# A change to a kernel

A Trainium2 kernel in raw Bass. Each change is traced through the code before it is run; then its result is given, and at the end why.

## The inputs

The reference program's inputs, by name, type and shape:

~~~text
L0_attn_y: float32 [8, 1024, 256]
L0_attn_Wq: float32 [1024, 256]
L0_attn_bq: float32 [1024]
L0_attn_Wk: float32 [1024, 256]
L0_attn_bk: float32 [1024]
L0_attn_Wv: float32 [1024, 256]
L0_attn_bv: float32 [1024]
L0_attn_Wo: float32 [256, 1024]
L0_attn_bo: float32 [256]
L0_ffn_router_w: float32 [64, 256]
L0_ffn_w_gate: float32 [64, 256, 192]
L0_ffn_w_up: float32 [64, 256, 192]
L0_ffn_w_down: float32 [64, 192, 256]
L0_ffn_ws_gate_up: float32 [256, 384]
L0_ffn_ws_down: float32 [192, 256]
~~~

## The kernel

This version passes the check below. Parts that the changes do not touch are left out, as marked.

~~~python
from contextlib import ExitStack
import concourse.bass as bass
from concourse import mybir
F32 = mybir.dt.float32
F32R = mybir.dt.float32r
BF16 = mybir.dt.bfloat16
U32 = mybir.dt.uint32
ALU = mybir.AluOpType
ACT = mybir.ActivationFunctionType
AX = mybir.AxisListType.X
P = 128
B, N, D = 8, 1024, 256
T = B * N
H, DK = 16, 64
HD = H * DK
PAIRS = H // 2
NP = B * PAIRS
E, TOPK, F, C = 64, 8, 192, 128
F2 = F - P
KD = D // P
TILES = T // P
KT = N // P
# ... lines 23 to 25 left out
HALF = 512
UNIT = 4
UNITS = TILES // UNIT
HIGH, LOW = 0, 1
DMA = 16
def alone(engine, met, *waits):
    waits = [(sem, v if isinstance(v, int) else engine.to_reg(v)) for sem, v in waits]
    engine.wait_ge(*met)
    for sem, value in waits:
        engine.wait_ge(sem, value)
def known(v, least):
    return isinstance(v, int) and v < least
def f32(ap):
    return ap.bitcast(F32)
def norm_stage(nc, ctx, io, keep):
    def sb(name, shape, dt=F32):
        return ctx.enter_context(nc.sbuf_tensor(name, shape, dt))
    def sem(name):
        return ctx.enter_context(nc.semaphore(name))
    psum, ident, masks = keep["psum"], keep["ident"], keep["masks"]
# ... lines 46 to 50 left out
    x_in = sb("x_in", [P, 2, UNIT, D])
# ... lines 52 to 125 left out
    x_v = io["x"].rearrange("(u t p) d -> u p t d", p=P, t=UNIT)
    rows_v = io["rows"][0:T, :].rearrange("(u t p) d -> u p t d", p=P, t=UNIT)
    moe_v = io["moe"][0:T, :].rearrange("(u t p) d -> u p t d", p=P, t=UNIT)
    block = ctx.enter_context(nc.Block())
    @block.sync
    def _(sp):
# ... lines 132 to 151 left out
        def unit(i, par, ahead):
            u = i * 2 + par
            if ahead:
                alone(sp, (x_loaded, DMA), (x_loaded, DMA * (u + 2)), (normed_ready, u + 1))
                sp.dma_start(x_in[:, par], x_v[bass.ds(u + 2, 1)].rearrange("o p t d -> (o p) t d")
                             ).then_inc(x_loaded, DMA)
            one = bass.ds(u, 1)
            def after(sem, per_unit, *wait):
                if known(u, 1):
                    sp.wait_ge(*wait)
                else:
                    alone(sp, (x_loaded, DMA), (sem, DMA * per_unit * u), wait)
            after(normed_stored, 1, normed_ready, u + 1)
            sp.dma_start(rows_v[one, :, :, 0:D].rearrange("o p t d -> (o p) t d"), normed[:, par]
                         ).then_inc(normed_stored, DMA)
            after(xt_stored, 4, xt_lows, u + 1)
            for part, tile in ((HIGH, xt_high), (LOW, xt_low)):
                for k in range(KD):
                    sp.dma_start(io["xt"][bass.ds(i, 1), :, part, k, par * HALF:(par + 1) * HALF]
                                 .rearrange("o p c -> (o p) c"), f32(tile[:, par, k, :])).then_inc(xt_stored, DMA)
            after(weight_stored, 1, weight_ready, u + 1)
            sp.dma_start(rows_v[one, :, :, D:ROW].rearrange("o p t d -> (o p) t d"), weight[:, par]
                         ).then_inc(weight_stored, DMA)
            for t in range(UNIT):
                if t == 0:
                    after(v_stored, UNIT, v_copied, (u * UNIT + t) * 2 + 2)
                else:
                    sp.wait_ge(v_copied, (u * UNIT + t) * 2 + 2)
                sp.dma_start(io["v"][bass.ds(i * PAIRS, PAIRS), :, par * UNIT + t, :].rearrange("h p c -> p h c"),
                             values[:, par, t, :].rearrange("p (h c) -> p h c", c=P)).then_inc(v_stored, DMA)
            after(shared_stored, 1, shared_ready, 2 * u + 2)
            sp.dma_start(moe_v[one].rearrange("o p t d -> (o p) t d"), shared[:, par]).then_inc(shared_stored, DMA)
# ... lines 184 to 209 left out
    def _(pool):
# ... lines 211 to 227 left out
        def unit(i, par, more):
            u = i * 2 + par
            pool.wait_ge(chosen_ready, u + 1)
            nc.gpsimd.tensor_copy(masks[:, bass.ds(u * UNIT, UNIT), :], chosen[:]).then_inc(mask_kept, 1)
            if more:
                power(u + 1)
                low_part(u + 1, 1 - par)
# ... lines 235 to 261 left out
    def _(act):
# ... lines 263 to 280 left out
        def unit(i, par, more, weights=None):
            u = i * 2 + par
            def values_out(lo, hi):
                for n in range(lo, hi):
                    act.wait_ge(v_filled, 8 * u + n + 1)
                    if n == 0 and not known(u, 2):
                        act.wait_ge(v_stored, DMA * UNIT * (u - 1))
                    nc.scalar.copy(values[:, par, n // 2, (n % 2) * HALF:(n % 2 + 1) * HALF],
                                   psum[:, 6 + n % 2, :]).then_inc(v_copied, 1)
            def one_plus_exp(c, rows):
                bank = down_ps if c else gate_ps
                act.wait_ge(gu_filled, 2 * u + c + 1)
                if not known(u, 1):
                    act.wait_ge(hidden_ready, 2 * (u - 1) + c + 1)
                nc.scalar.activation(exp_g[0:rows, c, :], bank[0:rows, :], ACT.Exp, scale=-1.0).then_inc(act_own, 1)
                act.wait_ge(act_own, 2 * u + c + 1)
                if c:
                    nc.scalar.copy(up_rest[:], bank[F2:P, :])
                nc.scalar.activation(exp_g[0:rows, c, :], exp_g[0:rows, c, :], ACT.Copy, bias=1.0
                                     ).then_inc(exp_g_ready, 1)
            one_plus_exp(0, P)
            values_out(0, 2)
            one_plus_exp(1, F2)
            values_out(2, 5)
            if more:
                copy_xt(u + 1, 1 - par)
            values_out(5, 8)
            if weights:
                weight_high(weights)
            if more:
                router_exp(u + 1)
            if not known(u, 2):
                act.wait_ge(shared_stored, DMA * (u - 1))
            for n in range(2):
                act.wait_ge(down_filled, 2 * u + n + 1)
                bank = up_ps if n else down_ps
                nc.scalar.copy(shared[:, par, 2 * n:2 * n + 2, :],
                               bank.rearrange("p (t d) -> p t d", d=D)).then_inc(shared_ready, 1)
# ... lines 319 to 330 left out
    def _(dve):
        NORM_LINKS, VEC = 7, 20
        def weight_low(n):
            part = wv if n == 0 else wqk
# ... lines 335 to 429 left out
    def _(pe):
# ... lines 431 to 471 left out
        def unit(i, par, more):
            u = i * 2 + par
            pe.wait_ge(xt_lows, u + 1)
            gate_up(u, par, 0)
            values_in(u, par, 0, 2)
            gate_up(u, par, 1)
            values_in(u, par, 2, 5)
            if more:
                transposes(u + 1, 1 - par)
            values_in(u, par, 5, 8)
            if more:
                route(u + 1, 1 - par)
            pe.wait_ge(hidden_ready, 2 * u + 2)
            if known(u, 1):
                pe.wait_ge(rest_zero, 2)
            for n in range(2):
                bank = up_ps if n else down_ps
                for t in range(2):
                    cols = slice((2 * n + t) * P, (2 * n + t + 1) * P)
                    nc.tensor.matmul(bank[:, t * D:(t + 1) * D], hidden0[:, cols], ws_d0[:],
                                     start=True, stop=False)
                    last = nc.tensor.matmul(bank[:, t * D:(t + 1) * D], hidden1[:, cols], ws_d1[:],
                                            start=False, stop=True)
                last.then_inc(down_filled, 1)
# ... lines 496 to 516 left out
SLOTS = 4
GROUP = KT // 2
RING = 3
SCORES = 4 * KT
SHUFFLES = 12
QUADS = 4 * SLOTS
# ... lines 523 to 535 left out
def run_steps(engine, step):
    for s, flags in HEAD:
        step(s, s % 2, flags)
    with engine.Fori(0, (LOOP1 - LOOP0) // 2) as i:
# ... lines 540 to 542 left out
        step(s, s % 2, flags)
def present(name, g, flags):
    fin, att, nxt, prj = flags
# ... lines 546 to 551 stand in the diff
    return j + (g >= 1) + (g >= 3)
SUM_PLACE = (25, 8)
def ring_before(s, place, fin):
    if place < RING:
        last = max(m for m in range(SCORES + 2) if m % RING == place)
        return "score", SCORES * (s - 1) + last - 2 + 1
    before = place - RING
# ... lines 559 to 576 left out
def load_weights_of(sp, io, keep, p, par):
# ... lines 578 to 580 left out
    sp.dma_start(keep["bias"][:, par, :], one(io["bqk"], hp, "p w", "(o p) w")).then_inc(keep["w_loaded"], DMA)
def attention_stage(nc, ctx, io, keep):
    def sb(name, shape, dt=F32):
        return ctx.enter_context(nc.sbuf_tensor(name, shape, dt))
    def sem(name):
        return ctx.enter_context(nc.semaphore(name))
    psum, ident = keep["psum"], keep["ident"]
    ring = [psum[:, b, :] for b in range(RING)]
    out_ps = psum[:, 3, :]
    work = psum[:, 4:8, :]
# ... lines 591 to 599 stand in the diff
    v_sb = sb("v_sb", [P, 2, KT, P])
    out_raw = sb("out_raw", [P, 2, HALF])
    sum_all = sb("sum_all", [P, 2, HALF])
    ones = sb("ones", [P, DK])
# ... lines 604 to 606 left out
    w_d0 = sb("w_d0", [P, 2, D])
    w_d1 = sb("w_d1", [P, 2, D])
# ... lines 609 to 613 left out
    x_et = sb("x_et", [P, KD, P])
    up_gate = sb("up_gate", [P, 3 * P])
    up_rest = sb("up_rest_e", [F2, P])
# ... lines 617 to 622 stand in the diff
    x_loaded, w_loaded = keep["x_loaded"], keep["w_loaded"]
    v_loaded = sem("v_loaded")
    pj_filled = sem("pj_filled")
    highs_ready = sem("highs_ready")
    lows_ready = sem("lows_ready")
    placed = sem("placed")
    quad_filled = sem("quad_filled")
    quad_reduced = sem("quad_reduced")
# ... lines 631 to 634 left out
    probs_ready = sem("probs_ready")
    pv_done = sem("pv_done")
    sums_added = sem("sums_added")
    sum_filled = sem("sum_filled")
    sum_copied = sem("sum_copied")
    recip_ready = sem("recip_ready")
    out_ready = sem("out_ready")
    out_stored = (sem("out_stored0"), sem("out_stored1"))
# ... lines 643 to 650 left out
    y_weighted = sem("y_weighted")
# ... lines 652 to 657 left out
    scattered = sem("scattered")
# ... lines 659 to 672 left out
    block = ctx.enter_context(nc.Block())
    @block.tensor
    def _(pe):
        def ring_free(s, place, fin):
            kind, count = ring_before(s, place, fin)
            if not known(count, 1):
                pe.wait_ge(*((probs_ready, at_most(count, SCORES * NP)) if kind == "score" else (sum_copied, count)))
        def score(s, par, fin, g, i, h):
# ... lines 681 to 684 left out
            if j == 0:
                if known(s, 1):
                    pe.wait_ge(ones_row, 1)
                pe.wait_ge(placed, DMA * SHUFFLES * (s + 1))
            keys = slice(kt * P, (kt + 1) * P)
            cols = slice(half * HALF, (half + 1) * HALF)
# ... lines 691 to 697 stand in the diff
            fin, att, nxt, prj = flags
            if q == 0:
                pe.wait_ge(highs_ready, 4 * (s + 2))
            if q % 2 == 0:
                if prj:
                    pe.wait_ge(lows_ready, 4 * (s + 2) + g + 1)
# ... lines 704 to 710 left out
                if att and g == 3:
                    pe.wait_ge(y_weighted, s + 1)
            if not known(QUADS * (s + 1) + 2 * q, 1):
                pe.wait_ge(quad_reduced, QUADS * (s + 1) + 2 * q)
            for part in range(2):
                for h in range(2):
# ... lines 717 to 719 left out
                    if part == 1:
                        last.then_inc(quad_filled, 1)
        def pv(p, par, gg):
            pe.wait_ge(probs_ready, SCORES * p + 8 * (gg + 1))
# ... lines 724 to 790 left out
        def head():
# ... lines 792 to 847 left out
            pe.wait_ge(quad_reduced, 2 * GROUP)
            nc.tensor.transpose(psum[:, 3, 0:P], merged[:, 0:P], ident[:]).then_inc(turn_filled[0], 1)
# ... lines 850 to 857 left out
            pe.wait_ge(lows_ready, 8)
        def step(s, par, flags):
            fin, att, nxt, prj = flags
            for g in range(SLOTS):
# ... lines 862 to 871 left out
                if g == 2 and att:
                    add_up(s, 0, fin)
                if g > 0 and att:
# ... lines 875 to 882 stand in the diff
            if name == "PJ":
                which, half = g % 2, g // 2
                if g == 0 and not known(s, 0):
                    act.wait_ge(placed, DMA * SHUFFLES * (s + 1))
                act.wait_ge(pj_filled, 4 * (s + 2) + g + 1)
                nc.scalar.activation(high[:, par, which, half * HALF:(half + 1) * HALF], work[:, 0, :],
                                     ACT.Identity, bias=bias[:, par, which:which + 1]).then_inc(highs_ready, 1)
            elif name == "XT":
                act.wait_ge(xt_filled, s + 1)
                nc.scalar.copy(x_et[:].rearrange("p k c -> p (k c)"), work[:, 1, 0:D]).then_inc(xt_copied, 1)
            elif name == "GU":
# ... lines 894 to 898 left out
                nc.scalar.copy(up_rest[:], work[F2:P, 1, 2 * P:3 * P]).then_inc(gate_ready, 1)
            elif name == "DN":
                act.wait_ge(dn_filled, s + 1)
                if not known(s, 2):
                    act.wait_ge(scattered, DMA * (s - 1))
                nc.scalar.activation(y_e[:, par, :], work[:, 1, 0:D], ACT.Copy, scale=x_e[:, par, bass.ds(s + D, 1)]
                                     ).then_inc(y_weighted, 1)
        def head():
            act.wait_ge(has_ones, 1)
            for n, part in enumerate(halves):
                mine = slice(n * E // 2, (n + 1) * E // 2)
                nc.scalar.copy(running[part, :], psum[halves[0], 2, mine]).then_inc(running_ready, 1)
                nc.scalar.copy(has[part, 1, :], psum[halves[1], 2, mine]).then_inc(running_ready, 1)
            def first_high(s, g, bank):
                which, half = g % 2, g // 2
                act.wait_ge(pj_filled, 4 * (s + 2) + g + 1)
                nc.scalar.activation(high[:, s % 2, which, half * HALF:(half + 1) * HALF], bank,
                                     ACT.Identity, bias=bias[:, s % 2, which:which + 1]).then_inc(highs_ready, 1)
# ... lines 917 to 922 left out
            for g in range(SLOTS):
                first_high(-1, g, psum[:, SECOND[g], :])
            act.wait_ge(rows_stored, DMA * 4)
        def exp(s, g, i, h):
            kt, j = GROUP * (g % 2) + i, 8 * g + 2 * i + h
            act.wait_ge(scores_ready, SCORES * s + j + 1)
            if h == 0:
                if i == 0 and not known(4 * s + g - 1, 1):
                    act.wait_ge(pv_done, 4 * s + g - 1)
                added = 14 * s + max(kt, 1) - (0 if g >= 2 else 7)
                if not known(added, 1):
# ... lines 934 to 939 stand in the diff
                act.wait_ge(out_ready, 2 * p - 1 + half)
            nc.scalar.copy(sum_all[:, half, :], ring[SUM_PLACE[half] % RING]).then_inc(sum_copied, 1)
        def step(s, par, flags):
            fin, att, nxt, prj = flags
            for g in range(SLOTS):
                for n in range(2 * GROUP):
                    if att:
# ... lines 947 to 958 stand in the diff
        nc.vector.memset(merged[:], 0.0).then_inc(set_up, 1)
        nc.vector.memset(hidden[:], 0.0).then_inc(set_up, 1)
        nc.vector.memset(w_d1[:], 0.0).then_inc(set_up, 1)
        nc.vector.memset(has[:, 0, :], 1.0).then_inc(has_ones, 1)
        def reduce(s, q):
            for h in range(2):
                dve.wait_ge(quad_filled, QUADS * (s + 1) + 2 * q + h + 1)
                col = 2 * GROUP * (q // GROUP) + GROUP * h + q % GROUP
                nc.vector.tensor_reduce(out=merged[:, col:col + 1],
                                        in_=work[:, 2 * h:2 * h + 2, :].rearrange("p b c -> p (b c)"),
                                        axis=AX, op=ALU.max, negate=True).then_inc(quad_reduced, 1)
        def low_part(s, par, g, bank=None):
# ... lines 971 to 975 left out
            nc.vector.scalar_tensor_tensor(
                out=low[:, par, which, cols], in0=bank, scalar=bias[:, par, which:which + 1],
                in1=f32(high[:, par, which, cols]), op0=ALU.add, op1=ALU.subtract).then_inc(lows_ready, 1)
        def shift(p, half, bank=None):
# ... lines 980 to 985 left out
        def filler(s, par, flags, name):
# ... lines 987 to 1016 left out
            elif name.startswith("TOKEN") and nxt:
# ... lines 1018 to 1027 left out
                else:
                    if not known(s, 1):
                        dve.wait_ge(scattered, DMA * s)
# ... lines 1031 to 1033 left out
        def step(s, par, flags):
            fin, att, nxt, prj = flags
            for g in range(SLOTS):
# ... lines 1037 to 1048 left out
                for name in FILLERS[g][1]:
                    filler(s, par, flags, name)
                if nxt:
# ... lines 1052 to 1057 stand in the diff
                count[0] += 1
                ins.then_inc(tvec, 1)
                dve.wait_ge(tvec, count[0])
            dve.wait_ge(table_filled, 2)
            found = psum[:, 0:2, 0:E].rearrange("p n (e c) -> p c n e", c=2)
            nc.vector.tensor_copy(tile_of[:].rearrange("p (n e) -> p n e", n=2), found[:, 0])
            link(nc.vector.tensor_copy(base[:].rearrange("p (n e) -> p n e", n=2), found[:, 1]))
            nc.vector.tensor_scalar(keep["rank"][:], base[:], -1.0, slot_f[:, 0:1], ALU.mult, ALU.add)
            link(nc.vector.tensor_scalar(keep["valid"][:], tile_of[:], float(TILES), None, ALU.is_lt))
            link(nc.vector.tensor_scalar(base[:], tile_of[:], float(P), pad_row[:, 0:1], ALU.mult, ALU.subtract))
# ... lines 1068 to 1070 left out
            nc.vector.tensor_tensor(keep["count_row"][:], scratch[:], expert_i[:], ALU.add).then_inc(table_ready, 1)
        def head():
# ... lines 1073 to 1083 left out
            shift(0, 0, psum[:, 3, :])
            reduce(-1, 4)
            low_part(-1, 1, 0, psum[:, SECOND[0], :])
            reduce(-1, 5)
            low_part(-1, 1, 1, psum[:, SECOND[1], :])
            reduce(-1, 6)
            low_part(-1, 1, 2, psum[:, SECOND[2], :])
            low_part(-1, 1, 3, psum[:, SECOND[3], :])
            for n in range(3):
# ... lines 1093 to 1098 stand in the diff
        pool.wait_ge(standing, 1)
        nc.gpsimd.memset(f32(k_rest[DK:DK + 1, :, :, :]), 1.0).then_inc(ones_row, 1)
        pool.wait_ge(ones_row, 1)
        def gather_counts(s):
            nc.gpsimd.tensor_copy(count_slot[:], keep["count_row"][:, bass.ds(s + 1, 1)]).then_inc(slot_copied, 1)
            alone(pool, (standing, 1), (slot_copied, s + 2))
            nc.gpsimd.indirect_dma_start(
                out=count_rows[:], out_offset=None, in_=io["counts"],
                in_offset=bass.IndirectOffsetOnAxis(ap=count_slot[:, 0:1], axis=0)).then_inc(counts_loaded, DMA)
# ... lines 1108 to 1112 left out
        def step(s, par, flags):
# ... lines 1114 to 1117 left out
            for half in range(2) if att else ():
                for kt in range(1, KT):
# ... lines 1120 to 1127 left out
                    if kt == 1:
                        if not known(s, 1):
                            pool.wait_ge(sum_copied, 2 * s + half - 1)
                        first = probs[:, 0, :, :]
                    else:
                        first = sums[:, half, :, :]
                        pool.wait_ge(sums_added, 14 * s + 7 * half + kt - 1)
                    nc.gpsimd.tensor_tensor(sums[:, half, 0, :], first[:, 0, :], probs[:, kt, 0, :], ALU.add)
                    nc.gpsimd.tensor_tensor(sums[:, half, 1, :], first[:, 1, :], probs[:, kt, 1, :], ALU.add
                                            ).then_inc(sums_added, 1)
# ... lines 1138 to 1141 left out
            if att:
                waits = [(y_weighted, s + 1)]
                if not known(s, 1):
                    waits.append((scattered, DMA * s))
                alone(pool, (standing, 1), *waits)
                nc.gpsimd.indirect_dma_start(
                    out=io["moe"], out_offset=bass.IndirectOffsetOnAxis(ap=token[:, par:par + 1], axis=0),
                    in_=y_e[:, par, :], in_offset=None, compute_op=ALU.add).then_inc(scattered, DMA)
        def fetch(s, par):
            alone(pool, (standing, 1), (tokens_ready, s + 2))
            nc.gpsimd.indirect_dma_start(
                out=x_e[:, 1 - par, :], out_offset=None, in_=io["rows"],
# ... lines 1154 to 1161 stand in the diff
            if known(p, 1):
                sp.wait_ge(shift_ready[half], p + 1)
            else:
                alone(sp, (standing, 1), (shift_placed[half], DMA * p), (shift_ready[half], p + 1))
            sp.dma_start(f32(q_rest[DK:DK + 1, par, half, :, :]), f32(minus_max[:, half, :])
                         ).then_inc(shift_placed[half], DMA)
        def store(p, half):
            if known(p, 1):
                sp.wait_ge(out_ready, 2 * p + half + 1)
            else:
                alone(sp, (standing, 1), (out_stored[half], DMA * p), (out_ready, 2 * p + half + 1))
            sp.dma_start(one(io["ot"][:, :, half * HALF:(half + 1) * HALF], p, "p c", "(o p) c"), out_raw[:, half, :]
                         ).then_inc(out_stored[half], DMA)
        def place(pp):
            for h in range(2):
                head_rows = slice(DK * h, DK * (h + 1))
                top, bottom = slice(0, DK), slice(DK, P)
                for dst, to, src, which in ((k_full, top, high, 1), (k_full, bottom, high, 1),
                                            (q_full, top, high, 0), (q_full, bottom, low, 0),
                                            (k_rest, top, low, 1)):
                    sp.dma_start(f32(dst[to, pp, h, :]), f32(src[head_rows, pp, which, :])).then_inc(placed, DMA)
                sp.dma_start(f32(q_rest[0:DK, pp, :, h, :]),
                             f32(high[head_rows, pp, 0, :]).rearrange("p (n c) -> p n c", c=HALF)).then_inc(placed, DMA)
# ... lines 1185 to 1192 left out
        def load_values(p, pp):
            sp.dma_start(v_sb[:, pp], one(io["v"], p, "p t c", "(o p) t c")).then_inc(v_loaded, DMA)
        def head():
            load_values(0, 0)
            load_expert(0, 0)
            sp.wait_ge(lows_ready, 4)
# ... lines 1199 to 1204 left out
                             rows[:, 8 * n:8 * n + 8, :]).then_inc(rows_stored, DMA)
            shift_out(0, 0, 0)
        def step(s, par, flags):
# ... lines 1208 to 1213 stand in the diff
                    waits.append((placed, DMA * SHUFFLES * (s + 1)))
                if not known(s, 1):
                    waits.append((probs_ready, SCORES * s))
                alone(sp, (standing, 1), *waits)
                place(pp)
            if att:
                shift_out(s, par, 1)
            if nxt:
                waits = []
                if not known(s, 0):
                    waits.append((experts_loaded, 3 * DMA * (s + 1)))
                if not known(s, 1):
                    waits.append((y_weighted, s))
                alone(sp, (standing, 1), *waits)
                load_expert(p, pp)
            if nxt:
                waits = []
                if not known(s, 0):
                    waits.append((v_loaded, DMA * (s + 1)))
                if not known(s, 1):
                    waits.append((pv_done, 4 * s))
                alone(sp, (standing, 1), *waits)
                load_values(p, pp)
            if loads:
                alone(sp, (standing, 1), (w_loaded, 2 * DMA * (s + 3)), (lows_ready, 4 * (s + 2) + 2),
# ... lines 1239 to 1241 left out
            if fin:
                store(s - 1, 1)
            if nxt:
                shift_out(s + 1, pp, 0)
            if att:
                store(s, 0)
# ... lines 1248 to 1453 stand in the diff
    io["rows"] = dram("rows", [T + C, ROW])
    io["moe"] = dram("moe", [T + C, D])
    io["xt"] = dram("xt", [B, P, 2, KD, N])
    io["v"] = dram("v", [NP, P, KT, P])
    io["wqk"] = dram("wqk_parts", [PAIRS, P, 2, 2, KD, P])
    io["counts"] = dram("counts_rows", [TILES * E, P])
    io["ot"] = dram("ot", [NP, P, N])
    with ExitStack() as ctx:
        keep = {
            "psum": ctx.enter_context(nc.psum_tensor("psum", [P, 8, HALF], F32)),
            "ident": ctx.enter_context(nc.sbuf_tensor("ident", [P, P], F32)),
        }
# ... lines 1466 to 1474 stand in the diff
        keep["count_row"] = ctx.enter_context(nc.sbuf_tensor("count_row", [P, E], U32))
        with ExitStack() as mctx:
            def table(name, shape, dt=F32):
                keep[name] = mctx.enter_context(nc.sbuf_tensor(name, shape, dt))
# ... lines 1479 to 1485 left out
            with ExitStack() as sub:
                norm_stage(nc, sub, io, keep)
# ... lines 1488 to 1490 left out
            table("tile_of", [P, E])
            table("base", [P, E])
            table("scratch", [P, E])
# ... lines 1494 to 1501 stand in the diff
    from concourse.bass_utils import run_bass_kernel_spmd
    a = {k.replace("L0_", ""): np.asarray(v) for k, v in inputs.items()}
    arrays = {
        "x": a["attn_y"].reshape(T, D),
        "wq": a["attn_Wq"].T, "wk": a["attn_Wk"].T, "wv": a["attn_Wv"].T, "wo": a["attn_Wo"].T,
        "bqk": np.stack([a["attn_bq"].reshape(PAIRS, P), a["attn_bk"].reshape(PAIRS, P)], axis=-1),
        "bv": a["attn_bv"].reshape(PAIRS, P).T, "bo": a["attn_bo"].reshape(KD, P).T,
        "router": a["ffn_router_w"].T,
# ... lines 1510 to 1515 left out
    io, feed = {}, {}
    for name, v in arrays.items():
        v = np.ascontiguousarray(v)
        feed[f"in_{name}"] = v
        io[name] = nc.dram_tensor(f"in_{name}", v.shape, F32, kind="ExternalInput").ap()
    io["out"] = nc.dram_tensor("out_y", (T, D), F32, kind="ExternalOutput").ap()
# ... lines 1522 to 1524 left out
~~~

## The check

Each version is built for the chip and then run in the instruction-level simulator with its race detector on. The run must end, and the outputs must be finite and agree with the reference within bounds. A version can fail by a data race, a semaphore race, a deadlock, NaN or inf, wrong values, a read of memory that it has not written, or a refusal by the build. The simulator fills memory that was never written with NaN and refuses most reads of bytes that still belong to an earlier tile.

## Change 1, to the kernel above

~~~diff
--- before.py
+++ after.py
@@ -546,6 +546,10 @@
     if name == "MT":
         return nxt if g == 2 else att
     return flags[HAS_ITEM[name]]
+def is_step(s, n):
+    return isinstance(s, int) and s == n
+BATCH = 4
+PIECES = 4
 def at_most(v, most):
     return min(v, most) if isinstance(v, int) else v
 def ring_place(g, j):
@@ -591,9 +595,11 @@
     probs = sb("probs", [P, KT, 2, HALF])
     sums = sb("sums", [P, 2, 2, HALF])
     q_full = sb("q_full", [P, 2, 2, N], F32R)
-    q_rest = sb("q_rest", [DK + 1, 2, 2, 2, HALF], F32R)
+    q_rest = sb("q_rest", [P, 2, 2, 2, HALF], F32R)
     k_full = sb("k_full", [P, 2, 2, N], F32R)
-    k_rest = sb("k_rest", [DK + 1, 2, 2, N], F32R)
+    k_rest = sb("k_rest", [P, 2, 2, N], F32R)
+    with ExitStack() as over:
+        ot32 = [over.enter_context(nc.sbuf_tensor(f"ot32_{par}", [P, PAIRS, HALF], F32)) for par in range(2)]
     high = sb("high", [P, 2, 2, N], F32R)
     low = sb("low", [P, 2, 2, N], F32R)
     x_t, w_qk, bias = keep["x_t"], keep["w_qk"], keep["bias"]
@@ -617,6 +623,40 @@
     silu = sb("silu_e", [P, 2 * P])
     hidden = sb("hidden_e", [P, 2 * P])
     y_e = sb("y_e", [P, 2, D])
+    bv = sb("bv", [P, PAIRS])
+    bo = sb("bo", [P, KD])
+    const = sb("const", [P, KD])
+    wo = x_t[:].rearrange("p a k c -> p a (k c)").rearrange("p a (h d) -> p a h d", d=D)
+    wo32 = keep["wo32"]
+    def ot(par, part, batch):
+        if part == HIGH:
+            return (k_full if batch else q_full)[:, par].rearrange("p h n -> p (h n)").rearrange(
+                "p (i c) -> p i c", c=HALF)
+        if batch:
+            return k_rest[:, par].rearrange("p h n -> p (h n)").rearrange("p (i c) -> p i c", c=HALF)
+        return q_rest[:, par].rearrange("p a h c -> p (a h) c")
+    projected = [v_sb[:, par].rearrange("p t c -> p (t c)").rearrange("p (k c) -> p k c", c=HALF) for par in range(2)]
+    x_out, moe_sb, rest, y = [probs[:, 2 * n:2 * n + 2].rearrange("p a h c -> p (a h c)").rearrange(
+        "p (q t d) -> p q t d", t=UNIT, d=D) for n in range(4)]
+    x_v = io["x"].rearrange("(u t p) d -> u p t d", p=P, t=UNIT)
+    moe_v = io["moe"][0:T, :].rearrange("(u t p) d -> u p t d", p=P, t=UNIT)
+    out_v = io["out"].rearrange("(u t p) d -> u p t d", p=P, t=UNIT)
+    parts = "o p t d -> (o p) t d"
+    loaded_w, loaded_b = keep["loaded_w"], sem("loaded_b")
+    wo_high = sem("wo_high")
+    wo_low = sem("wo_low")
+    const_filled = sem("const_filled")
+    const_ready = sem("const_ready")
+    ot_loaded = (sem("ot_loaded0"), sem("ot_loaded1"))
+    ot_high = sem("ot_high")
+    ot_low = sem("ot_low")
+    xm_loaded = sem("xm_loaded")
+    rest_ready = sem("rest_ready")
+    project_filled = sem("project_filled")
+    project_copied = sem("project_copied")
+    y_filled = sem("y_filled")
+    y_ready = sem("y_ready")
+    y_stored = sem("y_stored")
     set_up = sem("set_up")
     ones_row = sem("ones_row")
     standing = sem("standing")
@@ -691,7 +731,7 @@
             nc.tensor.matmul(out, k_full[:, par, h, keys], q_full[:, par, h, cols], start=True, stop=False)
             if g % 2 == 0 and i == 0 and h == 0:
                 pe.wait_ge(shift_placed[half], DMA * (s + 1))
-            nc.tensor.matmul(out, k_rest[:, par, h, keys], q_rest[:, par, half, h, :],
+            nc.tensor.matmul(out, k_rest[0:DK + 1, par, h, keys], q_rest[0:DK + 1, par, half, h, :],
                              start=False, stop=True).then_inc(scores_ready, 1)
         def quad(s, par, flags, q):
             g = q // 2
@@ -875,8 +915,67 @@
                     pv(s, par, g - 1)
                 if nxt:
                     quad(s, par, flags, 2 * g + 1)
+            if is_step(s, NP - 1):
+                pe.wait_ge(quad_reduced, QUADS * NP)
+                pe.wait_ge(wo_high, PIECES)
+                pe.wait_ge(wo_low, 1)
+                project(0, 0, 0)
+                pe.wait_ge(loaded_b, 2 * DMA)
+                for c in range(KD):
+                    for h in range(PAIRS):
+                        last = nc.tensor.matmul(psum[:, 7, c:c + 1], wo32[:, h, c * P:(c + 1) * P], bv[:, h:h + 1],
+                                                start=(h == 0), stop=(h == PAIRS - 1))
+                last.then_inc(const_filled, 1)
+                pe.wait_ge(y_weighted, NP)
+                project(0, 0, 1)
+        def project(u, par, c):
+            if not known(u, 2):
+                pe.wait_ge(project_copied, KD * (u - 2) + c + 1)
+            n = 0
+            for batch in range(2):
+                for t, o in ((HIGH, HIGH), (LOW, HIGH), (HIGH, LOW)):
+                    if c == 0:
+                        if o == HIGH and t == HIGH:
+                            pe.wait_ge(ot_high, 2 * u + batch + 1)
+                        elif o == LOW:
+                            pe.wait_ge(ot_low, 2 * u + batch + 1)
+                    for h in range(BATCH):
+                        last = nc.tensor.matmul(psum[:, 4 + 2 * par + c, :],
+                                                wo[:, t, batch * BATCH + h, c * P:(c + 1) * P],
+                                                ot(par, o, batch)[:, h, :], start=(n == 0), stop=(n == 3 * PAIRS - 1))
+                        n += 1
+            last.then_inc(project_filled, 1)
+        def turn(u, par):
+            pe.wait_ge(project_copied, KD * (u + 1))
+            if known(u, 2):
+                pe.wait_ge(probs_ready, SCORES * NP)
+                pe.wait_ge(sum_copied, 2 * NP)
+                pe.wait_ge(out_ready, 2 * NP)
+            else:
+                pe.wait_ge(y_ready, 2 * (u - 1))
+            for n in range(2):
+                for t in range(2):
+                    for c in range(KD):
+                        tok = slice((2 * n + t) * P, (2 * n + t + 1) * P)
+                        last = nc.tensor.transpose(psum[:, 2 * par + n, t * D + c * P:t * D + (c + 1) * P],
+                                                   projected[par][:, c, tok], ident[:])
+                last.then_inc(y_filled, 1)
+        def output():
+            pe.wait_ge(const_ready, 1)
+            project(1, 1, 0)
+            project(1, 1, 1)
+            turn(0, 0)
+            with pe.Fori(1, UNITS // 2) as i:
+                project(i * 2, 0, 0)
+                project(i * 2, 0, 1)
+                turn(i * 2 - 1, 1)
+                project(i * 2 + 1, 1, 0)
+                project(i * 2 + 1, 1, 1)
+                turn(i * 2, 0)
+            turn(UNITS - 1, 1)
         head()
         run_steps(pe, step)
+        output()
     @block.scalar
     def _(act):
         def item(s, par, g, name):
@@ -934,6 +1033,52 @@
                     act.wait_ge(sums_added, added)
             nc.scalar.activation(probs[:, kt, h, :], ring[ring_place(g, j) % RING], ACT.Exp, scale=SCALE
                                  ).then_inc(probs_ready, 1)
+        def split_weights(n):
+            if n == 0:
+                act.wait_ge(loaded_w, DMA)
+            pairs = slice(n * PAIRS // PIECES, (n + 1) * PAIRS // PIECES)
+            nc.scalar.copy(wo[:, HIGH, pairs], wo32[:, pairs]).then_inc(wo_high, 1)
+        def split_piece(n):
+            batch, h = divmod(n, BATCH)
+            if h == 0:
+                act.wait_ge(ot_loaded[batch], DMA)
+            last = nc.scalar.copy(ot(0, HIGH, batch)[:, h, :], ot32[0][:, n, :])
+            if h == BATCH - 1:
+                last.then_inc(ot_high, 1)
+        def split_high(u, par):
+            for batch in range(2):
+                act.wait_ge(ot_loaded[batch], DMA * (u + 1))
+                nc.scalar.copy(ot(par, HIGH, batch), ot32[par][:, batch * BATCH:(batch + 1) * BATCH]
+                               ).then_inc(ot_high, 1)
+        def project_out(u, par):
+            for c in range(KD):
+                act.wait_ge(project_filled, KD * u + c + 1)
+                if c == 0 and not known(u, 2):
+                    act.wait_ge(y_filled, 2 * (u - 1))
+                nc.scalar.activation(projected[par][:, c, :], psum[:, 4 + 2 * par + c, :], ACT.Identity,
+                                     bias=const[:, c:c + 1]).then_inc(project_copied, 1)
+        def store(v, par):
+            if not known(v, 1):
+                act.wait_ge(y_stored, DMA * v)
+            act.wait_ge(y_ready, 2 * (v + 1))
+            act.dma_start(out_v[bass.ds(v, 1)].rearrange(parts), y[:, par]).then_inc(y_stored, DMA)
+        def output():
+            def unit(u, par):
+                act.wait_ge(project_filled, KD * (u - 1))
+                split_high(u, par)
+                project_out(u - 1, 1 - par)
+                store(u - 2, par)
+            act.wait_ge(const_ready, 1)
+            project_out(0, 0)
+            unit(2, 0)
+            unit(3, 1)
+            with act.Fori(2, UNITS // 2) as i:
+                unit(i * 2, 0)
+                unit(i * 2 + 1, 1)
+            project_out(UNITS - 1, 1)
+            store(UNITS - 2, 0)
+            store(UNITS - 1, 1)
+            act.wait_ge(y_stored, DMA * UNITS)
         def empty(p, half):
             act.wait_ge(sum_filled, 2 * p + half + 1)
             if not known(p, 1):
@@ -947,12 +1092,19 @@
                         exp(s, g, n // 2, n % 2)
                     if ITEMS[g].get(n, "MT") != "MT" and present(ITEMS[g][n], g, flags):
                         item(s, par, g, ITEMS[g][n])
+                    if is_step(s, NP - 2) and g >= 2 and n % 4 == 3:
+                        split_weights(2 * (g - 2) + n // 4)
+                    if is_step(s, NP - 1) and g >= 1 and n % 2 and 4 * g + n // 2 < 12:
+                        split_piece(4 * g + n // 2 - 4)
                 if g == 0 and fin:
                     empty(s - 1, 1)
                 if g == 2 and att:
                     empty(s, 0)
+            if is_step(s, NP - 1):
+                split_high(1, 1)
         head()
         run_steps(act, step)
+        output()
     @block.vector
     def _(dve):
         nc.vector.memset(ones[:], 1.0).then_inc(set_up, 1)
@@ -1052,6 +1204,40 @@
                     reduce(s, 2 * g)
                 for name in FILLERS[g][2]:
                     filler(s, par, flags, name)
+                if is_step(s, NP - 1) and g == 0:
+                    dve.wait_ge(wo_high, PIECES)
+                    nc.vector.tensor_tensor(wo[:, LOW], wo32[:], f32(wo[:, HIGH]), ALU.subtract).then_inc(wo_low, 1)
+            if is_step(s, NP - 1):
+                split_low(0, 0)
+                dve.wait_ge(const_filled, 1)
+                dve.wait_ge(loaded_b, 2 * DMA)
+                nc.vector.tensor_tensor(const[:], psum[:, 7, 0:KD], bo[:], ALU.add).then_inc(const_ready, 1)
+                split_low(1, 1)
+        def split_low(u, par):
+            for batch in range(2):
+                dve.wait_ge(ot_high, 2 * u + batch + 1)
+                nc.vector.tensor_tensor(ot(par, LOW, batch), ot32[par][:, batch * BATCH:(batch + 1) * BATCH],
+                                        f32(ot(par, HIGH, batch)), ALU.subtract).then_inc(ot_low, 1)
+        def add_rest(u, par):
+            dve.wait_ge(rest_ready, u + 1)
+            if not known(u, 2):
+                dve.wait_ge(y_stored, DMA * (u - 1))
+            for n in range(2):
+                dve.wait_ge(y_filled, 2 * u + n + 1)
+                nc.vector.tensor_tensor(y[:, par, 2 * n:2 * n + 2, :],
+                                        psum[:, 2 * par + n, :].rearrange("p (t d) -> p t d", d=D),
+                                        rest[:, par, 2 * n:2 * n + 2, :], ALU.add).then_inc(y_ready, 1)
+        def output():
+            def unit(u, par):
+                split_low(u, par)
+                add_rest(u - 2, par)
+            unit(2, 0)
+            unit(3, 1)
+            with dve.Fori(2, UNITS // 2) as i:
+                unit(i * 2, 0)
+                unit(i * 2 + 1, 1)
+            add_rest(UNITS - 2, 0)
+            add_rest(UNITS - 1, 1)
         def table():
             count = [0]
             def link(ins):
@@ -1093,6 +1279,7 @@
                 filler(-1, 1, nxt, f"TOKEN{n}")
         head()
         run_steps(dve, step)
+        output()
     @block.gpsimd
     def _(pool):
         nc.gpsimd.memset(count_rows[:], 0.0).then_inc(standing, 1)
@@ -1154,8 +1341,20 @@
                 in_offset=bass.IndirectOffsetOnAxis(ap=token[:, 1 - par:2 - par], axis=0)
             ).then_inc(tokens_loaded, DMA)
         head()
+        def output():
+            def unit(u, par):
+                pool.wait_ge(xm_loaded, 2 * DMA * (u + 1))
+                if not known(u, 2):
+                    pool.wait_ge(y_ready, 2 * (u - 1))
+                nc.gpsimd.tensor_tensor(rest[:, par], x_out[:, par], moe_sb[:, par], ALU.add).then_inc(rest_ready, 1)
+            unit(0, 0)
+            unit(1, 1)
+            with pool.Fori(1, UNITS // 2) as i:
+                unit(i * 2, 0)
+                unit(i * 2 + 1, 1)
         run_steps(pool, step)
         pool.wait_ge(scattered, DMA * NP)
+        output()
     @block.sync
     def _(sp):
         def shift_out(p, par, half):
@@ -1208,6 +1407,18 @@
             fin, att, nxt, prj = flags
             loads = prj and not (isinstance(s, int) and s == NP - 3)
             p, pp = s + 1, 1 - par
+            if is_step(s, NP - 2):
+                sp.wait_ge(lows_ready, 4 * NP)
+                sp.dma_start(wo32[:], io["wo"].rearrange("(h p) d -> p h d", p=P)).then_inc(loaded_w, DMA)
+                sp.dma_start(bv[:], io["bv"]).then_inc(loaded_b, DMA)
+                sp.dma_start(bo[:], io["bo"]).then_inc(loaded_b, DMA)
+            if is_step(s, NP - 1):
+                for half in range(2):
+                    sp.wait_ge(out_stored[half], DMA * PAIRS)
+                sp.wait_ge(placed, DMA * SHUFFLES * NP)
+                sp.wait_ge(quad_filled, QUADS * NP)
+                load_output(0, 0, 0)
+                load_output(0, 1, 1)
             if nxt:
                 waits = [(lows_ready, 4 * (s + 2))]
                 if not known(s, 0):
@@ -1248,206 +1459,32 @@
             if loads:
                 alone(sp, (standing, 1), (lows_ready, 4 * (s + 2) + 4), (x_loaded[1], DMA * x_loads(s + 2)))
                 load_tokens(sp, io, keep, s + 3, 1)
-        sp.dma_start(keep["wo32"][:], io["wo"].rearrange("(h p) d -> p h d", p=P)).then_inc(keep["loaded_w"], DMA)
         head()
+        def load_output(b, half, par):
+            for n in range(2):
+                sp.dma_start(ot32[par][:, n * BATCH:(n + 1) * BATCH],
+                             io["ot"][bass.ds(b * PAIRS + n * BATCH, BATCH), :, half * HALF:(half + 1) * HALF]
+                             .rearrange("h p c -> p h c")).then_inc(ot_loaded[n], DMA)
+        def load_rest(u, par):
+            sp.dma_start(x_out[:, par], x_v[bass.ds(u, 1)].rearrange(parts)).then_inc(xm_loaded, DMA)
+            sp.dma_start(moe_sb[:, par], moe_v[bass.ds(u, 1)].rearrange(parts)).then_inc(xm_loaded, DMA)
+        def output():
+            sp.wait_ge(pv_done, 4 * NP)
+            sp.wait_ge(sums_added, 14 * NP)
+            sp.wait_ge(scattered, DMA * NP)
+            load_rest(0, 0)
+            load_rest(1, 1)
+            for half in range(2):
+                sp.wait_ge(out_stored[half], DMA * NP)
+            with sp.Fori(1, UNITS // 2) as i:
+                for par in range(2):
+                    u = i * 2 + par
+                    alone(sp, (loaded_w, DMA), (ot_loaded[0], DMA * u), (ot_loaded[1], DMA * u),
+                          (xm_loaded, 2 * DMA * u), (ot_low, 2 * (u - 1)), (rest_ready, u - 1))
+                    load_output(i, par, par)
+                    load_rest(u, par)
         run_steps(sp, step)
-        for half in range(2):
-            sp.wait_ge(out_stored[half], DMA * NP)
-def output_stage(nc, ctx, io, keep):
-    def sb(name, shape, dt=F32):
-        return ctx.enter_context(nc.sbuf_tensor(name, shape, dt))
-    def sem(name):
-        return ctx.enter_context(nc.semaphore(name))
-    psum, ident = keep["psum"], keep["ident"]
-    wo32, loaded_w = keep["wo32"], keep["loaded_w"]
-    wo = sb("wo", [P, 2, PAIRS, D], F32R)
-    bv = sb("bv", [P, PAIRS])
-    bo = sb("bo", [P, KD])
-    const = sb("const", [P, KD])
-    ot32 = sb("ot32", [P, 2, PAIRS, HALF])
-    ot = sb("ot_sb", [P, 2, 2, PAIRS, HALF], F32R)
-    projected = sb("projected", [P, 2, KD, HALF])
-    x_in = sb("x_out", [P, 2, UNIT, D])
-    moe = sb("moe_sb", [P, 2, UNIT, D])
-    rest = sb("rest", [P, 2, UNIT, D])
-    y = sb("y", [P, 2, UNIT, D])
-    loaded_b = sem("loaded_b")
-    wo_high = sem("wo_high")
-    wo_low = sem("wo_low")
-    const_filled = sem("const_filled")
-    const_ready = sem("const_ready")
-    ot_loaded = (sem("ot_loaded0"), sem("ot_loaded1"))
-    ot_high = sem("ot_high")
-    ot_low = sem("ot_low")
-    xm_loaded = sem("xm_loaded")
-    rest_ready = sem("rest_ready")
-    project_filled = sem("project_filled")
-    project_copied = sem("project_copied")
-    y_filled = sem("y_filled")
-    y_ready = sem("y_ready")
-    y_stored = sem("y_stored")
-    block = ctx.enter_context(nc.Block())
-    x_v = io["x"].rearrange("(u t p) d -> u p t d", p=P, t=UNIT)
-    moe_v = io["moe"][0:T, :].rearrange("(u t p) d -> u p t d", p=P, t=UNIT)
-    out_v = io["out"].rearrange("(u t p) d -> u p t d", p=P, t=UNIT)
-    parts = "o p t d -> (o p) t d"
-    BATCH = 4
-    def rounds(engine, unit):
-        unit(0, 0)
-        unit(0, 1)
-        with engine.Fori(1, UNITS // 2) as i:
-            unit(i, 0)
-            unit(i, 1)
-    @block.sync
-    def _(sp):
-        def unit(i, par):
-            u = i * 2 + par
-            waits = [(ot_loaded[0], DMA * u), (ot_loaded[1], DMA * u), (xm_loaded, 2 * DMA * u)] if not known(u, 1) else []
-            if not known(u, 2):
-                waits += [(ot_low, 2 * (u - 1)), (rest_ready, u - 1)]
-            if waits:
-                alone(sp, (loaded_w, DMA), *waits)
-            for n in range(2):
-                sp.dma_start(ot32[:, par, n * BATCH:(n + 1) * BATCH],
-                             io["ot"][bass.ds(i * PAIRS + n * BATCH, BATCH), :, par * HALF:(par + 1) * HALF]
-                             .rearrange("h p c -> p h c")).then_inc(ot_loaded[n], DMA)
-            if known(u, 1):
-                sp.dma_start(bv[:], io["bv"]).then_inc(loaded_b, DMA)
-                sp.dma_start(bo[:], io["bo"]).then_inc(loaded_b, DMA)
-            sp.dma_start(x_in[:, par], x_v[bass.ds(u, 1)].rearrange(parts)).then_inc(xm_loaded, DMA)
-            sp.dma_start(moe[:, par], moe_v[bass.ds(u, 1)].rearrange(parts)).then_inc(xm_loaded, DMA)
-        rounds(sp, unit)
-    @block.gpsimd
-    def _(pool):
-        def unit(i, par):
-            u = i * 2 + par
-            pool.wait_ge(xm_loaded, 2 * DMA * (u + 1))
-            if not known(u, 2):
-                pool.wait_ge(y_ready, 2 * (u - 1))
-            nc.gpsimd.tensor_tensor(rest[:, par], x_in[:, par], moe[:, par], ALU.add).then_inc(rest_ready, 1)
-        rounds(pool, unit)
-    @block.scalar
-    def _(act):
-        act.wait_ge(loaded_w, DMA)
-        nc.scalar.copy(wo[:, HIGH], wo32[:]).then_inc(wo_high, 1)
-        def project_out(u, par):
-            for c in range(KD):
-                act.wait_ge(project_filled, KD * u + c + 1)
-                if c == 0 and not known(u, 2):
-                    act.wait_ge(y_filled, 2 * (u - 1))
-                nc.scalar.activation(projected[:, par, c, :], psum[:, 2 * par + c, :], ACT.Identity,
-                                     bias=const[:, c:c + 1]).then_inc(project_copied, 1)
-        def unit(i, par):
-            u = i * 2 + par
-            if not known(u, 2):
-                act.wait_ge(project_filled, KD * (u - 1))
-            for n in range(2):
-                act.wait_ge(ot_loaded[n], DMA * (u + 1))
-                pairs = slice(n * BATCH, (n + 1) * BATCH)
-                nc.scalar.copy(ot[:, par, HIGH, pairs], ot32[:, par, pairs]).then_inc(ot_high, 1)
-            if known(u, 1):
-                act.wait_ge(const_ready, 1)
-            else:
-                project_out(u - 1, 1 - par)
-                if not known(u, 2):
-                    store(u - 2, par)
-        def store(v, par):
-            if not known(v, 1):
-                act.wait_ge(y_stored, DMA * v)
-            act.wait_ge(y_ready, 2 * (v + 1))
-            act.dma_start(out_v[bass.ds(v, 1)].rearrange(parts), y[:, par]).then_inc(y_stored, DMA)
-        unit(0, 0)
-        unit(0, 1)
-        unit(1, 0)
-        unit(1, 1)
-        with act.Fori(2, UNITS // 2) as i:
-            unit(i, 0)
-            unit(i, 1)
-        project_out(UNITS - 1, 1)
-        store(UNITS - 2, 0)
-        store(UNITS - 1, 1)
-        act.wait_ge(y_stored, DMA * UNITS)
-    @block.vector
-    def _(dve):
-        dve.wait_ge(wo_high, 1)
-        nc.vector.tensor_tensor(wo[:, LOW], wo32[:], f32(wo[:, HIGH]), ALU.subtract).then_inc(wo_low, 1)
-        def add_rest(u, par):
-            dve.wait_ge(rest_ready, u + 1)
-            if not known(u, 2):
-                dve.wait_ge(y_stored, DMA * (u - 1))
-            for n in range(2):
-                dve.wait_ge(y_filled, 2 * u + n + 1)
-                nc.vector.tensor_tensor(y[:, par, 2 * n:2 * n + 2, :],
-                                        psum[:, 4 + 2 * par + n, :].rearrange("p (t d) -> p t d", d=D),
-                                        rest[:, par, 2 * n:2 * n + 2, :], ALU.add).then_inc(y_ready, 1)
-        def unit(i, par):
-            u = i * 2 + par
-            for n in range(2):
-                pairs = slice(n * BATCH, (n + 1) * BATCH)
-                dve.wait_ge(ot_high, 2 * u + n + 1)
-                nc.vector.tensor_tensor(ot[:, par, LOW, pairs], ot32[:, par, pairs], f32(ot[:, par, HIGH, pairs]),
-                                        ALU.subtract).then_inc(ot_low, 1)
-            if known(u, 1):
-                dve.wait_ge(const_filled, 1)
-                dve.wait_ge(loaded_b, 2 * DMA)
-                nc.vector.tensor_tensor(const[:], psum[:, 7, 0:KD], bo[:], ALU.add).then_inc(const_ready, 1)
-            elif not known(u, 2):
-                add_rest(u - 2, par)
-        unit(0, 0)
-        unit(0, 1)
-        unit(1, 0)
-        unit(1, 1)
-        with dve.Fori(2, UNITS // 2) as i:
-            unit(i, 0)
-            unit(i, 1)
-        add_rest(UNITS - 2, 0)
-        add_rest(UNITS - 1, 1)
-    @block.tensor
-    def _(pe):
-        def project(u, par, c):
-            if not known(u, 2):
-                pe.wait_ge(project_copied, KD * (u - 2) + c + 1)
-            n = 0
-            for batch in range(2):
-                for t, o in ((HIGH, HIGH), (LOW, HIGH), (HIGH, LOW)):
-                    if c == 0:
-                        if o == HIGH and t == HIGH:
-                            pe.wait_ge(ot_high, 2 * u + batch + 1)
-                        elif o == LOW:
-                            pe.wait_ge(ot_low, 2 * u + batch + 1)
-                    for h in range(batch * BATCH, (batch + 1) * BATCH):
-                        last = nc.tensor.matmul(psum[:, 2 * par + c, :], wo[:, t, h, c * P:(c + 1) * P],
-                                                ot[:, par, o, h, :], start=(n == 0), stop=(n == 3 * PAIRS - 1))
-                        n += 1
-            last.then_inc(project_filled, 1)
-        def turn(u, par):
-            pe.wait_ge(project_copied, KD * (u + 1))
-            if not known(u, 2):
-                pe.wait_ge(y_ready, 2 * (u - 1))
-            for n in range(2):
-                for t in range(2):
-                    for c in range(KD):
-                        tok = slice((2 * n + t) * P, (2 * n + t + 1) * P)
-                        last = nc.tensor.transpose(psum[:, 4 + 2 * par + n, t * D + c * P:t * D + (c + 1) * P],
-                                                   projected[:, par, c, tok], ident[:])
-                last.then_inc(y_filled, 1)
-        def unit(i, par):
-            u = i * 2 + par
-            project(u, par, 0)
-            if known(u, 1):
-                pe.wait_ge(loaded_b, 2 * DMA)
-                for c in range(KD):
-                    for h in range(PAIRS):
-                        last = nc.tensor.matmul(psum[:, 7, c:c + 1], wo32[:, h, c * P:(c + 1) * P], bv[:, h:h + 1],
-                                                start=(h == 0), stop=(h == PAIRS - 1))
-                last.then_inc(const_filled, 1)
-            project(u, par, 1)
-            if not known(u, 1):
-                turn(u - 1, 1 - par)
-        pe.wait_ge(wo_high, 1)
-        pe.wait_ge(wo_low, 1)
-        rounds(pe, unit)
-        turn(UNITS - 1, 1)
+        output()
 def build(nc, io):
     def dram(name, shape):
         return nc.dram_tensor(name, shape, F32, kind="Internal").ap()
@@ -1466,9 +1503,10 @@
         for name in ("rank", "valid", "first"):
             keep[name] = ctx.enter_context(nc.sbuf_tensor(name, [P, E], F32))
         keep["x_t"] = ctx.enter_context(nc.sbuf_tensor("x_t", [P, 2, KD, N], F32R))
+        with ExitStack() as over:
+            keep["wo32"] = over.enter_context(nc.sbuf_tensor("wo32", [P, PAIRS, D], F32))
         keep["w_qk"] = ctx.enter_context(nc.sbuf_tensor("w_qk", [P, 2, 2, 2, KD, P], F32R))
         keep["bias"] = ctx.enter_context(nc.sbuf_tensor("bias", [P, 2, 2], F32))
-        keep["wo32"] = ctx.enter_context(nc.sbuf_tensor("wo32", [P, PAIRS, D], F32))
         keep["loaded_w"] = ctx.enter_context(nc.semaphore("loaded_w"))
         keep["x_loaded"] = tuple(ctx.enter_context(nc.semaphore(f"xt_loaded{n}")) for n in range(2))
         keep["w_loaded"] = ctx.enter_context(nc.semaphore("w_loaded"))
@@ -1494,8 +1532,6 @@
             table("rows_sb", [P, TILES // 2, P])
         with ExitStack() as sub:
             attention_stage(nc, sub, io, keep)
-        with ExitStack() as sub:
-            output_stage(nc, sub, io, keep)
 def kernel(**inputs):
     import numpy as np
     import concourse.bacc as bacc
~~~

### Trace

**Step 1. The diff in order.**
- Helpers: `is_step`, `BATCH = 4`, `PIECES = 4`.
- `q_rest`, `k_rest` grow to P partitions. `ot32[0]`, `ot32[1]` are allocated in a stack that closes before `high` and `low`.
- Views: `wo` over `x_t`, `ot` over `q_full/k_full/q_rest/k_rest`, `projected` over `v_sb`, `x_out/moe_sb/rest/y` over `probs`. New `bv`, `bo`, `const`, and the output semaphores.
- Score matmul sliced to `0:DK + 1`.
- PE: end of step NP-1 starts unit 0; `project` on banks 4–7, `turn` on banks 0–3.
- ACT: `split_weights` in step NP-2, `split_piece` in step NP-1, then `output`.
- DVE: `wo_low`, `split_low`, `const`, `add_rest`. Pool: `rest`.
- SP: `wo32`, `bv`, `bo` loads at NP-2; two `load_output` calls at NP-1; `load_rest` in `output`. `output_stage` goes.
- `build`: `wo32` overlays the bytes of `w_qk`.

**Step 2. Do the views and overlays have the right sizes?** Per partition, each `ot32` is 8·512·4 = 16384 bytes. `high` and `low` are each 2·2·1024·4 = 16384, so on a stack allocation `ot32[0]` lies on `high` and `ot32[1]` on `low`. `wo32` is 8·256·4 = 8192; `w_qk` is 2·2·2·2·128·4 = 8192. `x_t` holds 2048 values per part, which is 8·256. One parity of `v_sb` is 1024 = 2·512. Two `probs` key tiles are 2048 = 2·4·256. All match. Space falls, since `wo32` no longer has bytes of its own.

**Step 3. Is `w_qk` dead when `wo32` lands?** NP = 64. SP in step 62 does `sp.wait_ge(lows_ready, 4 * NP)`, that is 256. Step s produces lows of pair s+2, so pair 63 brings the count to 256. Each low follows its `pj_filled`, so PE reads of `w_qk` and `x_t` are over. ACT writes `wo[:, HIGH]` only after `loaded_w`, which follows that wait. At g = 2, 3 and n = 3, 7 the pieces are 0, 1, 2, 3, two pairs each: `wo_high` reaches 4, as PE and DVE ask. The last weight and token loads belong to pair 63 and were consumed. Closed by the `lows_ready` line.

**Step 4. Are `high` and `low` dead when `ot32` lands?** SP in step 63 waits `placed` ≥ 16·12·64, covering all shuffle DMAs, and `quad_filled` ≥ 16·64. The last quad increment is 16·63 + 2·7 + 2 = 1024. Quads end in PE's step 62, so SP blocking here does not wait on anything it has yet to issue: `shift_out(62, ..., 1)` was issued in its step 62. `out_stored[half]` ≥ 16·8 covers pairs 0 to 7, exactly the rows that b = 0 reads. No overlay race, no cycle.

**Step 5. Are the two loads distinguishable by their semaphore?** SP then issues:

`load_output(0, 0, 0)`
`load_output(0, 1, 1)`

Each loops n = 0, 1 with `.then_inc(ot_loaded[n], DMA)`. By hand the queue receives:
- u = 0, n = 0: `ot32[0][:, 0:4]`, `ot_loaded[0]` += 16
- u = 0, n = 1: `ot32[0][:, 4:8]`, `ot_loaded[1]` += 16
- u = 1, n = 0: `ot32[1][:, 0:4]`, `ot_loaded[0]` += 16
- u = 1, n = 1: `ot32[1][:, 4:8]`, `ot_loaded[1]` += 16

Nothing stands between the first and the third. Both are in flight on `ot_loaded[0]`. The consumer is `split_piece(0)`: `act.wait_ge(ot_loaded[batch], DMA)`, value 16.

Can the third DMA's increments help that wait reach 16? The Trainium skill's DMA page says the increment of 16 is made of separate per-engine increments, that completion is not FIFO per issuing engine, and that two DMAs in flight sharing one semaphore can let a wait for the first pass early. A value of 16 may therefore be, say, 12 from u = 0 and 4 from u = 1. `nc.scalar.copy(ot(0, HIGH, batch)[:, h, :], ot32[0][:, n, :])` may then read partitions not yet landed.

Does some line close it? The removed unit did: for u = 1 it had `(ot_loaded[0], DMA * u), (ot_loaded[1], DMA * u)` under `alone` before issuing. That went with `output_stage`. In the new code the `alone(... (ot_loaded[0], DMA * u) ...)` line exists only in the Fori, from u = 2. ACT's wait does not hold SP, and nothing makes SP pause between the two calls. The suspicion stands.

**Step 6. The same question for `xm_loaded`.** `load_rest(0, 0)` and `load_rest(1, 1)` issue four DMAs on one semaphore with no wait between. Pool's `unit(0, 0)` waits 2·16 = 32, which increments of u = 1's two DMAs can help meet while u = 0's are still landing. The old code waited `(xm_loaded, 2 * DMA * u)` before u = 1. This is a second instance, later in time. Within the Fori, u = 2 waits 64 and u = 3 waits 96 before issuing, so later trips are ordered.

**Step 7. `loaded_b`.** `bv` and `bo` share it, but every reader waits for 2·16, the whole sum; no partial wait exists. Good.

**Step 8. PSUM of the early start.** `project(0, 0, 0)` writes bank 4 after `quad_reduced` 1024, with the projections long consumed. `const` goes to bank 7, also covered by the quads' reductions. Bank 5 carries the expert items; `pe.wait_ge(y_weighted, NP)` precedes `project(0, 0, 1)`. `turn(0, 0)` writes banks 0 and 1 and `turn(1, 1)` banks 2 and 3; their waits cover `probs_ready`, `sum_copied` and `out_ready` in full. `project(1, 1, 1)` on bank 7 follows `const_ready`. Where the MT transposes of the steps land is left out; the half-1 `shift_placed` wait precedes the second matmul of the first g = 2 score in any case.

**Step 9. Parity of the operand overlays.** Step 63 has par 1, so `ot(0, ...)` touches only parity 0, last read by step 62's scores; ACT has already waited on those through `scores_ready`. Pieces run 4·1−4 = 0 through 4·2+3−4 = 7, with `ot_high` at 3 and 7. `split_high(1, 1)` follows all exps of step 63. DVE's `split_low` follows `ot_high`. `projected[0]` is `v_sb` parity 0, finished; parity 1 is written only after `project(1, 1, ...)`, which PE issues after the fin step's `pv`. `probs` reuse waits `pv_done` and `sums_added`.

**Step 10. Progress.** PE at the end of step 63 needs `wo_low` (DVE, g = 0), `ot_high` and `ot_low` 2. DVE gives `split_low(0, 0)` before waiting for `const_filled`. No cycle appears.

**Step 11. Weighing.** Overlays, banks and counts hold. The fault is in step 5: the unit-0 waits on `ot_loaded` at 16 can be met by increments of unit 1's DMAs, since the separating wait vanished. It is present on every schedule in program structure, and met before the `xm_loaded` instance. Stale data would be a consequence, but the detector should name the ambiguous wait first. The forecast is a semaphore race.

Verdict before the run: it fails with a semaphore race (chance of passing: 12 in 100).

### Result

The version failed with a semaphore race.

~~~text
SemaphoreRace: Activation (I-6070) waits for semaphore $148 ot_loaded0 >= 16, which can be met by SP (I-8557) (incremented it to 16) and also by SP (I-8559) (incremented it to 32): on hardware the wait may pass after either.
~~~

## Trying a fix

Step 5 found this fault: Activation's wait for `ot_loaded0 >= 16` is `split_piece(0)`, SP I-8557 (to 16) is unit 0's first load, and I-8559 (to 32) is unit 1's. SP must wait between them, on both semaphores; step 6's `xm_loaded` needs 32 likewise.

~~~diff
--- before.py
+++ after.py
@@ -1419,4 +1419,6 @@
                 sp.wait_ge(quad_filled, QUADS * NP)
                 load_output(0, 0, 0)
+                for n in range(2):
+                    sp.wait_ge(ot_loaded[n], DMA)
                 load_output(0, 1, 1)
             if nxt:
@@ -1474,4 +1476,5 @@
             sp.wait_ge(scattered, DMA * NP)
             load_rest(0, 0)
+            sp.wait_ge(xm_loaded, 2 * DMA)
             load_rest(1, 1)
             for half in range(2):
~~~

Unit 1's increments now come after the counted 16 on each `ot_loaded` and after the counted 32 on `xm_loaded`. The new waits need only loads already issued, so `shift_out(s, par, 1)` is delayed but no cycle forms. Counts and space stay the same. The remaining risk is a fault hidden by the first, in an overlay or a bank whose last use rests on left-out lines; most printed waits cover theirs. Chance of passing: 83 in 100.

The patched version passed the check.

The run confirms that both hunks together clear the check, on a simulator and not on a chip; the `xm_loaded` hunk was not tested alone. The patch cures the fault. It gives up the overlap of unit 0's and unit 1's loads, and it holds `shift_out(s, par, 1)` behind unit 0's landing. The `ot_loaded` waits and `load_output(0, 1, 1)` could instead stand after that call.

## Why change 1 failed

The deciding rule is on the Trainium skill's DMA page: up to 16 engines each post +1 as they finish, so with two DMAs in flight on one semaphore, a wait for the first can be filled partly by the second. In the kernel before the change, `output_stage` held unit 1's loads behind `alone` waits on both `ot_loaded` semaphores and on `xm_loaded`. By the same page a chip could be harmed, with ACT copying stale partitions of `ot32[0]`; not run.

The trace in hindsight. The forecast was right. Step 5 decided it: it set the partial wait against the loads in flight and named the removed `alone` wait.

Step 6's second fault on `xm_loaded` is real by the same rule, as Pool waits for 32 while four DMAs are in flight. The failing run stopped before reporting it. In the patched version `sp.wait_ge(xm_loaded, 2 * DMA)` stands between the two `load_rest` calls.

Step 2's placement of `ot32` over `high` and `low` assumes stack allocation, and step 8 left the MT transposes open because their lines are not printed. The passing run reported no fault in either place, though it does not show where those transposes land.

Step 8 is wrong in one detail. In the Fori, `u` is not a plain integer, so `turn(1, 1)` does not wait for `probs_ready`, `sum_copied` or `out_ready`; its `y_ready` wait there is for 0. Banks 2 and 3 are still covered, because PE has already met those three waits in `turn(0, 0)`.

To carry over. When a stage is merged into another and its first loads are issued back to back, check each DMA that shares a semaphore with an earlier one, if any reader waits for the smaller count. Its increments must still be ordered after the increments that the reader counts, or after the reader's wait itself.
